# Start-up constants of the attention operand `stack`: zero and one fills split by half between VectorE and GpSimd, new semaphores, and renumbered waits on `s_const`

A Trainium2 kernel in raw Bass, reviewed for correctness before it was run.

## The reference

~~~python
import numpy as np
import jax
import jax.numpy as jnp
def _softmax(x, axis=-1):
    return jax.nn.softmax(x, axis=axis)
def _gelu(x):
    return jax.nn.gelu(x, approximate=True)
def _silu(x):
    return jax.nn.silu(x)
def _sigmoid(x):
    return jax.nn.sigmoid(x)
def _layernorm(x, axis=-1, eps=1e-05):
    m = jnp.mean(x, axis=axis, keepdims=True)
    v = jnp.var(x, axis=axis, keepdims=True)
    return (x - m) / jnp.sqrt(v + eps)
def _scatter_add(tgt, idx, src, axis=0):
    return tgt.at[idx].add(src)
def _segment_sum(src, seg, n):
    return jax.ops.segment_sum(src, seg, n)
kernel_name = 'mk_hybrid_d1_jaxref_r8_db9910'
def setup_inputs(seed: int=0):
    np.random.seed(seed)
    _w = jnp.asarray
    def _L0_attn_a_setup():
        import jax, jax.numpy as jnp
        import numpy as np
        D_MODEL = 256
        NUM_HEADS = 16
        DK = D_MODEL // NUM_HEADS
        key = jax.random.key(seed)
        kx, kq, kk, kv, ko = jax.random.split(key, 5)
        s = 1.0 / np.sqrt(D_MODEL)
        return {'x': jax.random.normal(kx, (4, 256, D_MODEL), dtype=jnp.float32), 'Wq': jax.random.normal(kq, (D_MODEL, D_MODEL), dtype=jnp.float32) * s, 'Wk': jax.random.normal(kk, (D_MODEL, D_MODEL), dtype=jnp.float32) * s, 'Wv': jax.random.normal(kv, (D_MODEL, D_MODEL), dtype=jnp.float32) * s, 'Wo': jax.random.normal(ko, (D_MODEL, D_MODEL), dtype=jnp.float32) * s}
    _L0_attn_a_in = _L0_attn_a_setup()
    def _L0_attn_b_setup():
        import jax, jax.numpy as jnp
        import numpy as np
        B, L, H, NH = (2, 256, 256, 16)
        K = H // NH
        EPS = 1e-05
        SCALE = K ** (-0.5)
        def _gla(q, k, v, g):
            def step(S, xs):
                q_t, k_t, v_t, g_t = xs
                S = jnp.exp(g_t)[:, :, None] * S + k_t[:, :, None] * v_t[:, None, :]
                o_t = jnp.einsum('bk,bkv->bv', q_t, S)
                return (S, o_t)
            S0 = jnp.zeros((q.shape[0], q.shape[2], v.shape[2]), dtype=q.dtype)
            xs = (jnp.swapaxes(q, 0, 1), jnp.swapaxes(k, 0, 1), jnp.swapaxes(v, 0, 1), jnp.swapaxes(g, 0, 1))
            _, o = jax.lax.scan(step, S0, xs)
            return jnp.swapaxes(o, 0, 1)
        key = jax.random.key(seed)
        k0, k1, k2, k3, k4 = jax.random.split(key, 5)
        std = 0.02
        return {'hidden_states': jax.random.normal(k0, (B, L, H), dtype=jnp.float32), 'Wq': jax.random.normal(k1, (K, H), dtype=jnp.float32) * std, 'Wk': jax.random.normal(k2, (K, H), dtype=jnp.float32) * std, 'Wog': jax.random.normal(k3, (H, H), dtype=jnp.float32) * std, 'Wig': jax.random.normal(k4, (H, H), dtype=jnp.float32) * std, 'g_weight': jnp.ones((H,), dtype=jnp.float32)}
    _L0_attn_b_in = _L0_attn_b_setup()
    def _L0_ffn_setup():
        import jax, jax.numpy as jnp
        import numpy as np
        HIDDEN = 256
        INTER = 1024
        COMPRESSION = 128.9
        def _n_ctrl(out_size, in_size):
            return max(16, int(out_size * in_size / COMPRESSION))
        def _catmull_rom_grid(n_ctrl, n_samples):
            t = np.linspace(0.0, n_ctrl - 1.0, n_samples, dtype=np.float64)
            i = np.clip(np.floor(t).astype(np.int64), 0, n_ctrl - 2)
            f = (t - i).astype(np.float32)
            idx = np.stack([np.clip(i + k, 0, n_ctrl - 1) for k in (-1, 0, 1, 2)], axis=0)
            return (jnp.asarray(idx.astype(np.int32)), jnp.asarray(f))
        def spline_reconstruct(control_points, out_size, in_size):
            n = out_size * in_size
            idx, f = _catmull_rom_grid(control_points.shape[0], n)
            p0, p1, p2, p3 = (control_points[idx[0]], control_points[idx[1]], control_points[idx[2]], control_points[idx[3]])
            f2 = f * f
            f3 = f2 * f
            w = 0.5 * (2.0 * p1 + (p2 - p0) * f + (2.0 * p0 - 5.0 * p1 + 4.0 * p2 - p3) * f2 + (3.0 * p1 - p0 - 3.0 * p2 + p3) * f3)
            return w.reshape(out_size, in_size)
        key = jax.random.key(seed)
        k0, k1, k2, k3 = jax.random.split(key, 4)
        hidden_states = jax.random.normal(k0, (4, 256, HIDDEN), dtype=jnp.float32)
        gate_cp = jax.random.normal(k1, (_n_ctrl(INTER, HIDDEN),), dtype=jnp.float32) * 0.02
        up_cp = jax.random.normal(k2, (_n_ctrl(INTER, HIDDEN),), dtype=jnp.float32) * 0.02
        down_cp = jax.random.normal(k3, (_n_ctrl(HIDDEN, INTER),), dtype=jnp.float32) * 0.02
        return {'hidden_states': hidden_states, 'gate_cp': gate_cp, 'up_cp': up_cp, 'down_cp': down_cp}
    _L0_ffn_in = _L0_ffn_setup()
    _d = {'L0_attn_a_x': _L0_attn_a_in['x'], 'L0_attn_a_Wq': _L0_attn_a_in['Wq'], 'L0_attn_a_Wk': _L0_attn_a_in['Wk'], 'L0_attn_a_Wv': _L0_attn_a_in['Wv'], 'L0_attn_a_Wo': _L0_attn_a_in['Wo'], 'L0_attn_b_Wq': _L0_attn_b_in['Wq'], 'L0_attn_b_Wk': _L0_attn_b_in['Wk'], 'L0_attn_b_Wog': _L0_attn_b_in['Wog'], 'L0_attn_b_Wig': _L0_attn_b_in['Wig'], 'L0_attn_b_g_weight': _L0_attn_b_in['g_weight'], 'L0_ffn_gate_cp': _L0_ffn_in['gate_cp'], 'L0_ffn_up_cp': _L0_ffn_in['up_cp'], 'L0_ffn_down_cp': _L0_ffn_in['down_cp']}
    _x0 = _d['L0_attn_a_x']
    _d['L0_attn_a_x'] = jax.random.normal(jax.random.fold_in(jax.random.key(seed), 1), (16, 256, 256), dtype=_x0.dtype)
    del _x0
    return _d
def reference(L0_attn_a_x, L0_attn_a_Wq, L0_attn_a_Wk, L0_attn_a_Wv, L0_attn_a_Wo, L0_attn_b_Wq, L0_attn_b_Wk, L0_attn_b_Wog, L0_attn_b_Wig, L0_attn_b_g_weight, L0_ffn_gate_cp, L0_ffn_up_cp, L0_ffn_down_cp):
    def _L0_attn_a_ref(x, Wq, Wk, Wv, Wo):
        import jax, jax.numpy as jnp
        import numpy as np
        D_MODEL = 256
        NUM_HEADS = 16
        DK = D_MODEL // NUM_HEADS
        B, S, D = x.shape
        H, dk = (NUM_HEADS, DK)
        q = (x @ Wq.T).reshape(B, S, H, dk).transpose(0, 2, 1, 3)
        k = (x @ Wk.T).reshape(B, S, H, dk).transpose(0, 2, 1, 3)
        v = (x @ Wv.T).reshape(B, S, H, dk).transpose(0, 2, 1, 3)
        scores = jnp.einsum('bhqd,bhkd->bhqk', q, k) / jnp.sqrt(jnp.float32(dk))
        causal = jnp.tril(jnp.ones((S, S), dtype=bool))
        scores = jnp.where(causal, scores, jnp.finfo(scores.dtype).min)
        probs = jax.nn.softmax(scores, axis=-1)
        attn = jnp.einsum('bhqk,bhkd->bhqd', probs, v)
        attn = attn.transpose(0, 2, 1, 3).reshape(B, S, D)
        return attn @ Wo.T
    def _L0_attn_b_ref(hidden_states, Wq, Wk, Wog, Wig, g_weight):
        import jax, jax.numpy as jnp
        import numpy as np
        B, L, H, NH = (2, 256, 256, 16)
        K = H // NH
        EPS = 1e-05
        SCALE = K ** (-0.5)
        def _gla(q, k, v, g):
            def step(S, xs):
                q_t, k_t, v_t, g_t = xs
                S = jnp.exp(g_t)[:, :, None] * S + k_t[:, :, None] * v_t[:, None, :]
                o_t = jnp.einsum('bk,bkv->bv', q_t, S)
                return (S, o_t)
            S0 = jnp.zeros((q.shape[0], q.shape[2], v.shape[2]), dtype=q.dtype)
            xs = (jnp.swapaxes(q, 0, 1), jnp.swapaxes(k, 0, 1), jnp.swapaxes(v, 0, 1), jnp.swapaxes(g, 0, 1))
            _, o = jax.lax.scan(step, S0, xs)
            return jnp.swapaxes(o, 0, 1)
        x = hidden_states
        q = x @ Wq.T
        k_sig = jax.nn.sigmoid(x @ Wk.T)
        q = jax.nn.silu(q) * SCALE
        gf = jax.nn.log_sigmoid(-k_sig)
        o = _gla(q, k_sig, x, gf)
        go = o @ Wog.T + x @ Wig.T
        rms = o * jax.lax.rsqrt(jnp.mean(o * o, axis=-1, keepdims=True) + EPS) * g_weight
        return rms * go * jax.nn.sigmoid(go)
    def _L0_ffn_ref(hidden_states, gate_cp, up_cp, down_cp):
        import jax, jax.numpy as jnp
        import numpy as np
        HIDDEN = 256
        INTER = 1024
        COMPRESSION = 128.9
        def _n_ctrl(out_size, in_size):
            return max(16, int(out_size * in_size / COMPRESSION))
        def _catmull_rom_grid(n_ctrl, n_samples):
            t = np.linspace(0.0, n_ctrl - 1.0, n_samples, dtype=np.float64)
            i = np.clip(np.floor(t).astype(np.int64), 0, n_ctrl - 2)
            f = (t - i).astype(np.float32)
            idx = np.stack([np.clip(i + k, 0, n_ctrl - 1) for k in (-1, 0, 1, 2)], axis=0)
            return (jnp.asarray(idx.astype(np.int32)), jnp.asarray(f))
        def spline_reconstruct(control_points, out_size, in_size):
            n = out_size * in_size
            idx, f = _catmull_rom_grid(control_points.shape[0], n)
            p0, p1, p2, p3 = (control_points[idx[0]], control_points[idx[1]], control_points[idx[2]], control_points[idx[3]])
            f2 = f * f
            f3 = f2 * f
            w = 0.5 * (2.0 * p1 + (p2 - p0) * f + (2.0 * p0 - 5.0 * p1 + 4.0 * p2 - p3) * f2 + (3.0 * p1 - p0 - 3.0 * p2 + p3) * f3)
            return w.reshape(out_size, in_size)
        gate_w = spline_reconstruct(gate_cp, INTER, HIDDEN)
        up_w = spline_reconstruct(up_cp, INTER, HIDDEN)
        down_w = spline_reconstruct(down_cp, HIDDEN, INTER)
        gate = jnp.einsum('bsh,ih->bsi', hidden_states, gate_w)
        up = jnp.einsum('bsh,ih->bsi', hidden_states, up_w)
        inter = jax.nn.silu(gate) * up
        return jnp.einsum('bsi,hi->bsh', inter, down_w)
    x = L0_attn_a_x
    x = x + _L0_attn_a_ref(_layernorm(x, axis=-1), L0_attn_a_Wq, L0_attn_a_Wk, L0_attn_a_Wv, L0_attn_a_Wo)
    x = x + _L0_ffn_ref(_layernorm(x, axis=-1), L0_ffn_gate_cp, L0_ffn_up_cp, L0_ffn_down_cp)
    x = x + _L0_attn_b_ref(_layernorm(x, axis=-1), L0_attn_b_Wq, L0_attn_b_Wk, L0_attn_b_Wog, L0_attn_b_Wig, L0_attn_b_g_weight)
    x = x + _L0_ffn_ref(_layernorm(x, axis=-1), L0_ffn_gate_cp, L0_ffn_up_cp, L0_ffn_down_cp)
    return x
_drawn_inputs = setup_inputs
def setup_inputs(seed=0):
    import zlib
    import numpy as np
    out = dict(_drawn_inputs(seed))
    spreads = {'L0_attn_b_g_weight': (1.0, 0.2)}
    factors = {'L0_attn_b_Wog': 2.934}
    for name, (base, spread) in spreads.items():
        noise = np.random.default_rng([zlib.crc32(name.encode()), seed]).standard_normal(out[name].shape)
        drawn = base * np.exp(spread * noise) if base else spread * noise
        out[name] = jnp.asarray(drawn.astype(out[name].dtype))
    for name, factor in factors.items():
        out[name] = (out[name] * factor).astype(out[name].dtype)
    return out
~~~

## The kernel before

This version passed the check below.

Parts that the change does not touch are left out, as marked.

~~~python
from contextlib import ExitStack
import numpy as np
import concourse.bass as bass
from concourse import mybir
ACT = mybir.ActivationFunctionType
ALU = mybir.AluOpType
AX = mybir.AxisListType
F32 = mybir.dt.float32
F32R = mybir.dt.float32r
BF16 = mybir.dt.bfloat16
P = 128
B = 16
S = 256
D = 256
NT = B * S // P
TB = S // P
CT = D // P
H = 16
DK = D // H
HH = 8
NP = H // 2
EPS = 1e-5
NEG = -3.0e38
INTER = 1024
MT = INTER // P
N_CTRL = 2033
WIN = 6
FRONT = 2
BACK = 3
N_CP = FRONT + N_CTRL + BACK
KG = 16
NG = 7
GR = NG * KG
GROW = 2.0 ** 60
BIG = 3.0e38
LEAD = 2
K_S = 65
K_ST = 67
ZROW = 64
MROW = 65
class Signals:
    pass
def spline_basis():
# ... lines 44 to 52 left out
    ]
    rows = np.arange(n) // D
    base = 127 * (rows // 64) + 2 * (rows % 64) - FRONT
    phi = np.zeros((n, WIN))
    for k in range(4):
# ... lines 58 to 81 left out
def build(nc, x, a_wq, a_wk, a_wv, a_wo, b_wq, b_wk, b_wog, b_wig, g_weight, cps, phi, windows, out):
    outer = ExitStack()
    with outer:
        def sb(name, shape, dt, where=outer):
            return where.enter_context(nc.sbuf_tensor(name, shape, dt))
        sems = {}
        def sem(name):
            sems[name] = outer.enter_context(nc.semaphore(name))
            return sems[name]
        bank = [outer.enter_context(nc.psum_tensor(f"bank{n}", [P, 512], F32)) for n in range(4)]
        pair_a = outer.enter_context(nc.psum_tensor("pair_a", [P, 2, 512], F32))
        pair_b = outer.enter_context(nc.psum_tensor("pair_b", [P, 2, 512], F32))
        bank_t, bank_p, bank_o, bank_y = bank
        prep_bank = bank + [pair_a[:, 0], pair_a[:, 1], pair_b[:, 0], pair_b[:, 1]]
        X = sb("X", [P, NT, D], F32)
# ... lines 97 to 111 left out
        with ExitStack() as at:
# ... lines 113 to 120 left out
            stage = sb("stage", [P, 2, 4, S], F32R, at)
            stack = sb("stack", [K_ST, 2, 2, 2, HH, S], F32R, at)
            V = sb("V", [P, 2, TB, H, 32], F32, at)
            mx = sb("mx", [P, 2, HH, 3], F32, at)
# ... lines 125 to 147 left out
            gw_row = sb("gw_row", [P, D], F32, ft)
            win = sb("win", [GR, 6, S], F32, ft)
            gx_hi = sb("gx_hi", [P, 2, TB, D], F32R, ft)
            gx_lo = sb("gx_lo", [P, 2, TB, D], F32R, ft)
            gT_hi = sb("gT_hi", [P, 2, CT, S], F32R, ft)
            gT_lo = sb("gT_lo", [P, 2, CT, S], F32R, ft)
            qk_hi = sb("qk_hi", [GR, 2, S], F32R, ft)
            qk_lo = sb("qk_lo", [GR, 2, S], F32R, ft)
            am_hi = sb("am_hi", [P, TB, S], F32R, ft)
            am_lo = sb("am_lo", [P, TB, S], F32R, ft)
            goT_hi = sb("goT_hi", [P, CT, S], F32R, ft)
            goT_lo = sb("goT_lo", [P, CT, S], F32R, ft)
            junk = sb("junk", [P, D], F32, ft)
            ssq = sb("ssq", [P, TB], F32, ft)
            vs = sb("vs", [P, TB], F32, ft)
            rr = sb("rr", [P, TB], F32, ft)
        row = iter(range(3 * MT))
        def gwork(n, parts=P):
            r = next(row)
            for _ in range(n - 1):
                next(row)
            return spline[0:parts, r:r + n, :]
        gx, am, rms, gsig, gout, gmul = (gwork(2) for _ in range(6))
        sig, qk = gwork(2, GR), gwork(2, GR)
        dec, qsig, kwn, dq, dk, qsil, fq, fk = (gwork(1, GR)[:, 0] for _ in range(8))
        heads = nc.dram_tensor("heads", [2, 2, 4, HH, DK, S], F32, kind="Internal").ap()
        s_x = [sem(f"x_loaded{n}") for n in range(3)]
        s_w = sem("weights_loaded")
        s_cp = sem("control_points_loaded")
        s_ident = sem("ident_made")
        s_const = sem("constants_made")
        s_prep_ps, s_prep_hi, s_prep_lo = sem("prep_turned"), sem("prep_high"), sem("prep_low")
        s_fturn, s_fhi, s_flo = sem("spline_turned"), sem("spline_high"), sem("spline_low")
        s_gc, s_gload = sem("gla_constants_made"), sem("gla_constants_loaded")
        per = {}
        def counted(name, n):
            s = sem(name)
            per[s.name] = n
            return s
        a_bn, a_mv, a_ve = counted("a_bn", 2), counted("a_mv", 2), counted("a_ve", 1)
        a_xn = counted("a_xn", 2)
        a_xl = counted("a_xl", 1)
        a_qkl = counted("a_qkl", 2)
        a_mx = counted("a_mx", NP)
        a_m = counted("a_m", 4)
        a_mh, a_ml = counted("a_mh", 2), counted("a_ml", 2)
        a_rd, a_at = counted("a_rd", 2), counted("a_at", 2)
        a_atl = counted("a_atl", 1)
        a_res = counted("a_res", 1)
        by_dve = [a_bn, a_mv, a_ve, a_xn, a_xl, a_qkl, a_mx, a_m, a_mh, a_ml, a_rd, a_at, a_atl, a_res]
        a_rs, a_pm = counted("a_rs", 1), counted("a_pm", NP)
        a_sp4 = counted("a_spl", 9)
        by_pool = [a_rs, a_pm, a_sp4]
        a_xh, a_qkh = counted("a_xh", 1), counted("a_qkh", 2)
        a_v, a_e = counted("a_v", 1), counted("a_e", NP)
        a_o, a_ath = counted("a_o", 2), counted("a_ath", 1)
        a_pr = counted("a_pr", 3)
        by_act = [a_pr, a_xh, a_qkh, a_v, a_e, a_o, a_ath]
        a_xT, a_qkp, a_vp = counted("a_xT", 1), counted("a_qkp", 2), counted("a_vp", 1)
        a_sp, a_mT, a_stp = counted("a_sp", NP), counted("a_mT", 2), counted("a_stp", NP)
        a_pv, a_ot, a_atT, a_y = counted("a_pv", NP), counted("a_ot", 2), counted("a_atT", 1), counted("a_y", 1)
        by_pe = [a_xT, a_qkp, a_vp, a_sp, a_mT, a_stp, a_pv, a_ot, a_atT, a_y]
        N_STACK = 4
# ... lines 211 to 213 left out
        a_phi = counted("a_phi", 16)
        passed_dve, passed_pool = sem("passed_dve"), sem("passed_pool")
        passed_act, passed_sp = sem("passed_act"), sem("passed_sp")
        s_out = sem("out_stored")
        def ffn_semaphores(tag):
            f = Signals()
# ... lines 220 to 255 left out
        def mm3(pe, dst, l_hi, l_lo, r_hi, r_lo, first, last):
            pe.matmul(dst, l_hi, r_hi, start=first, stop=False)
            pe.matmul(dst, l_hi, r_lo, start=False, stop=False)
            return pe.matmul(dst, l_lo, r_hi, start=False, stop=last)
        phi_t = phi.rearrange("j p (m c) -> j p m c", m=WIN)
        x_t = x.rearrange("b (t p) c -> p (b t) c", p=P)
        out_t = out.rearrange("b (t p) c -> p (b t) c", p=P)
        bank_y4 = bank_y[:, :].rearrange("p (t h w) -> p t h w", t=TB, h=HH)
        def run_periods(eng, period):
            period(0, 0, 0, prev=False)
            period(1, 0, 1)
            with eng.Fori(1, B // 2 - 2) as j:
                period(2 * j, j, 0)
                period(2 * j + 1, j, 1)
            period(B - 4, B // 2 - 2, 0)
            period(B - 3, B // 2 - 2, 1, nxt3=False)
            period(B - 2, B // 2 - 1, 0, nxt2=False, nxt3=False)
            period(B - 1, B // 2 - 1, 1, nxt=False, nxt2=False, nxt3=False)
        PAIRS = B // 2
        def run_pairs(period):
            def run(eng):
                period(0, 0, prev=False)
                with eng.Fori(0, PAIRS // 2 - 1) as j:
                    period(2 * j + 1, 1)
                    period(2 * j + 2, 0)
                period(PAIRS - 1, 1, nxt=False)
            return run
        def run_gla(eng, period):
            period(0, 0, prev=False)
            with eng.Fori(0, B // 2 - 2) as j:
                period(2 * j + 1, 1)
                period(2 * j + 2, 0)
            period(B - 3, 1)
            period(B - 2, 0, nxt2=False)
            period(B - 1, 1, nxt2=False, nxt=False)
            period(B, 0, nxt2=False, nxt=False, cur=False)
        def turned_down(t):
            return t.rearrange("p (c x q) -> p c q x", c=CT, q=4)
        block = outer.enter_context(nc.Block())
        @block.sync
        def _(sp):
# ... lines 297 to 300 left out
                sp.dma_start(bnat[:, n, :], w).then_inc(s_w, 16)
            sp.dma_start(X[:, TB:2 * TB, :], x_t[:, TB:2 * TB, :]).then_inc(s_x[1], 16)
            sp.dma_start(basis[:, 0], phi_t[0, :, :, 0:P]).then_inc(a_phi, 16)
            for w in range(3):
                for half in range(2):
                    window = bass.AP(tensor=cps.tensor, offset=w * N_CP + 127 * half,
                                     ap=[[2, 64], [254, MT], [1, WIN]])
                    sp.dma_start(cpw[64 * half:64 * half + 64, w], window).then_inc(s_cp, 16)
            sp.dma_start(X[:, 2 * TB:, :], x_t[:, 2 * TB:, :]).then_inc(s_x[2], 16)
            lead(sp, a_stk + a_md + a_wr + [a_phi])
            def stack_half(b, u, h, after_use=True):
                sp.wait_ge(a_qkh, upto(a_qkh, b, h + 1))
                sp.sem_inc(passed_sp, 1)
                sp.wait_ge(a_qkl, upto(a_qkl, b, h + 1))
                sp.sem_inc(passed_sp, 1)
                if after_use:
                    sp.wait_ge(a_stp, upto(a_stp, b - 2, 4 * h + 4))
                sp.dma_start(heads[u, h].rearrange("n h d t -> (h d) n t"),
                             stage[:, h].bitcast(F32)).then_inc(a_wr[h], 16)
                sp.wait_ge(a_wr[h], upto(a_wr[h], b, 16))
                for r in range(2):
                    sp.dma_start(stack[DK * r:DK * r + DK, u, h].bitcast(F32),
                                 heads[u, h, 2 * r:2 * r + 2].rearrange("n h d t -> d (n h) t")).then_inc(a_stk[h], 16)
                for n in range(2):
                    sp.dma_start(stack[2 * DK:3 * DK, u, h, n].bitcast(F32),
                                 heads[u, h, 3 * n].rearrange("h d t -> d h t")).then_inc(a_stk[h], 16)
            def max_rows(b, u, h):
                sp.wait_ge(a_ml, upto(a_ml, b, h + 1))
                for n in range(2):
                    sp.dma_start(stack[MROW + n:MROW + n + 1, u, h, 0, :, :].bitcast(F32),
                                 mrow[:, h, n, :].bitcast(F32)).then_inc(a_md[h], 16)
            sp.wait_ge(s_const, 3)
            for b in range(2):
                stack_half(b, b, 0, False)
                stack_half(b, b, 1, False)
            max_rows(0, 0, 0)
            def period(b, j, u, prev=True, nxt=True, nxt2=True, nxt3=True):
                max_rows(b, u, 1)
                if nxt:
                    sp.wait_ge(a_sp4, upto(a_sp4, b - 1, 9))
                    sp.sem_inc(passed_sp, 1)
                    tile = j + u
                    sp.dma_start(basis[:, 1 - u], phi_t[bass.ds(tile, 1), :, :, (1 - u) * P:(1 - u) * P + P]
                                 .rearrange("j p m c -> (j p) m c")).then_inc(a_phi, 16)
                if nxt2:
                    stack_half(b + 2, u, 0)
                if nxt:
                    max_rows(b + 1, 1 - u, 0)
                if nxt2:
                    stack_half(b + 2, u, 1)
            run_periods(sp, period)
            sp.wait_ge(s_fturn, 1)
            sp.dma_start(gw_row[:, :], g_weight.rearrange("(o c) -> o c", o=1).to_broadcast([P, D])
                         ).then_inc(s_gload, 16)
            sp.dma_start(win[:, :, :], windows).then_inc(s_gload, 16)
            with sp.Fori(0, PAIRS) as g:
                sp.wait_ge(f2.res, upto(f2.res, g, 2))
                sp.dma_start(out_t[:, bass.ds(2 * TB * g, 2 * TB), :],
                             X[:, bass.ds(2 * TB * g, 2 * TB), :]).then_inc(s_out, 16)
            sp.wait_ge(s_out, 16 * PAIRS)
        @block.gpsimd
        def _(pool):
            pool.memset(ident[:, :], 0.0).then_inc(s_ident, 1)
            pool.wait_ge(s_ident, 1)
            pool.affine_select(out=ident[:, :], in_=ident[:, :], compare_op=ALU.not_equal, fill=1.0, base=0,
                               pattern=[[-1, P]], channel_multiplier=1).then_inc(s_ident, 1)
            lead(pool, by_pool + f1.pool + f2.pool + g_.pool)
            pool.wait_ge(s_ident, 2)
            pool.memset(stack[64:K_ST, :, :, 0].bitcast(F32), 0.0).then_inc(s_const, 1)
            pool.memset(stack[64:K_ST, :, :, 1].bitcast(F32), 1.0).then_inc(s_const, 1)
            pool.wait_ge(s_const, 2)
            pool.memset(stack[32:64].bitcast(F32), 0.0).then_inc(s_const, 1)
            pool.wait_ge(s_const, 3)
            pool.memset(causal_neg[:, :, :], 0.0).then_inc(s_const, 1)
            pool.memset(half_neg[:, :, :], -0.5).then_inc(s_const, 1)
            pool.memset(V[:, :, :, :, DK:DK + 1], 1.0).then_inc(s_const, 1)
            pool.memset(V[:, :, :, :, DK + 1:32], 0.0).then_inc(s_const, 1)
            pool.wait_ge(s_const, 7)
            pool.affine_select(out=causal_neg[:, :, :], in_=causal_neg[:, :, :], compare_op=ALU.is_ge,
                               fill=NEG, base=0, pattern=[[0, 2], [-1, P]],
                               channel_multiplier=1).then_inc(s_const, 1)
            pool.wait_ge(s_ident, 2)
            pool.tensor_copy(ident16[:, :], ident[:, :]).then_inc(s_const, 1)
            def rstd(b, u):
                pool.wait_ge(a_ve, upto(a_ve, b, 1))
                pool.tensor_tensor(rs[:, u, :], ve[:, u, :], half_neg[:, 0, :], ALU.pow).then_inc(a_rs, 1)
            def mask(b, p):
                pool.wait_ge(a_e, upto(a_e, b, p + 1))
                pool.sem_inc(passed_pool, 1)
                diag = prob[:, p % 2, :, 0:2 * P].rearrange("p h (t q) -> p h t q", t=2)
                pool.affine_select(out=diag, in_=diag, compare_op=ALU.is_ge, fill=0.0, base=0,
                                   pattern=[[0, 2], [0, 2], [1, P]], channel_multiplier=-1).then_inc(a_pm, 1)
            def spline_rows(b, j, u, w):
                steps = 3 * w
                pool.wait_ge(a_pr, upto(a_pr, b, w + 1))
                pool.tensor_tensor(prod[:, 0:3], prod[:, 0:3], prod[:, 3:6], ALU.add).then_inc(a_sp4, 1)
                pool.wait_ge(a_sp4, upto(a_sp4, b, steps + 1))
                pool.tensor_tensor(prod[:, 0], prod[:, 0], prod[:, 1], ALU.add).then_inc(a_sp4, 1)
                pool.wait_ge(a_sp4, upto(a_sp4, b, steps + 2))
                pool.sem_inc(passed_pool, 1)
                pool.tensor_tensor(spline[:, bass.ds(MT * w + j, 1), P * u:P * u + P], prod[:, 0:1],
                                   prod[:, 2:3], ALU.add).then_inc(a_sp4, 1)
            rstd(0, 0)
            rstd(1, 1)
            rstd(2, 0)
            pool.wait_ge(s_prep_lo, 7)
            def period(b, j, u, prev=True, nxt=True, nxt2=True, nxt3=True):
                for p in range(NP):
                    mask(b, p)
                    if p == 4 and nxt3:
                        rstd(b + 3, 1 - u)
                    if p in (2, 4, 7):
                        spline_rows(b, j, u, p // 3)
            run_periods(pool, period)
            def ffn(f):
# ... lines 416 to 468 left out
                        g_residual(n - 1)
                run_gla(pool, period)
            pool.wait_ge(s_fturn, 1)
            pool.memset(causal01[:, :, :], 1.0).then_inc(s_gc, 1)
            pool.wait_ge(s_gc, 1)
            pool.affine_select(out=causal01[:, 0, 0:P], in_=causal01[:, 0, 0:P], compare_op=ALU.is_ge, fill=0.0,
                               base=0, pattern=[[1, P]], channel_multiplier=-1).then_inc(s_gc, 1)
            pool.affine_select(out=causal01[:, 1, :], in_=causal01[:, 1, :], compare_op=ALU.is_ge, fill=0.0,
                               base=-P, pattern=[[1, S]], channel_multiplier=-1).then_inc(s_gc, 1)
            pool.wait_ge(s_flo, 3 * MT // 2)
            pool.memset(dk[:, S - 1:S], 0.0).then_inc(s_gc, 1)
            ffn(f1)
            gla()
            ffn(f2)
        @block.tensor
        def _(pe):
            lead(pe, by_pe + f1.pe + f2.pe + g_.pe)
            pe.wait_ge(s_ident, 2)
            pe.wait_ge(s_w, 16 * 8)
            for n in range(6):
                dst = prep_bank[n][:, :].rearrange("p (c o) -> p c o", c=CT)
                for o in range(CT):
                    for c in range(CT):
                        t = pe.transpose(dst[:, c, P * o:P * o + P], wnat[:, n, o, P * c:P * c + P], ident[:, :])
                t.then_inc(s_prep_ps, 1)
            for n in range(2):
                for c in range(CT):
                    t = pe.transpose(prep_bank[6][:, KG * (2 * n + c):KG * (2 * n + c) + KG],
                                     bnat[:, n, P * c:P * c + P], ident[0:KG, 0:KG])
            t.then_inc(s_prep_ps, 1)
            pe.wait_ge(s_prep_lo, 7)
            pe.wait_ge(s_const, 9)
            def turn_x(b, u):
                pe.wait_ge(a_xn, upto(a_xn, b, 2))
                for c in range(CT):
                    for t in range(TB):
                        i = pe.transpose(bank_t[:, S * c + P * t:S * c + P * t + P], xn[:, t, P * c:P * c + P], ident[:, :])
                i.then_inc(a_xT, 1)
            def proj_qk(b, u, h):
                for n, w in enumerate((wq, wk)):
                    for c in range(CT):
                        cols = slice(P * h, P * h + P)
                        i = mm3(pe, bank_p[:, S * n:S * n + S], w[0][:, c, cols], w[1][:, c, cols],
                                xT_hi[:, u, c, :], xT_lo[:, u, c, :], c == 0, c == CT - 1)
                i.then_inc(a_qkp, 1)
            def proj_v(b, u):
                for t in range(TB):
                    for c in range(CT):
                        tok = slice(P * t, P * t + P)
                        i = mm3(pe, bank_y[:, D * t:D * t + D], xT_hi[:, u, c, tok], xT_lo[:, u, c, tok],
                                wv[0][:, c, :], wv[1][:, c, :], c == 0, c == CT - 1)
                i.then_inc(a_vp, 1)
            def scores(b, u, p):
                h = p // 4
                if p % 4 == 0:
                    pe.wait_ge(a_stk[h], upto(a_stk[h], b, 16 * N_STACK))
                pe.wait_ge(a_mx, upto(a_mx, b, p))
                for n in range(2):
                    hd = (2 * p + n) % HH
                    for t, at_col in ((1, 0), (0, S)):
                        pe.matmul(pair_b[:, n, at_col:at_col + S], stack[0:K_S, u, h, 0, hd, P * t:P * t + P],
                                  stack[0:K_S, u, h, 1, hd, :], start=(t == 1), stop=False)
                    i = pe.matmul(pair_b[:, n, P:3 * P], ident16[:, :],
                                  causal_neg[:, :, :].rearrange("p a b -> p (a b)"), start=False, stop=True)
                i.then_inc(a_sp, 1)
            def turn_max(b, h):
# ... lines 535 to 538 left out
            def shifted(b, u, p):
# ... lines 540 to 543 left out
                for n in range(2):
                    hd = (2 * p + n) % HH
                    for t, at_col in ((1, 0), (0, S)):
                        i = pe.matmul(pair_a[:, n, at_col:at_col + S], stack[0:K_ST, u, h, 1, hd, P * t:P * t + P],
                                      stack[0:K_ST, u, h, 0, hd, :], start=True, stop=True)
                i.then_inc(a_stp, 1)
            def weigh(b, u, p):
# ... lines 551 to 556 left out
                for n in range(2):
                    at = 32 * ((2 * p + n) % 4)
                    pe.matmul(bank_o[at:at + 32, S * g:S * g + S], V[:, u, 0, 2 * p + n, :],
                              prob[:, p % 2, n, P:3 * P], start=True, stop=False, tile_position=(0, at))
                for n in range(2):
                    at = 32 * ((2 * p + n) % 4)
                    i = pe.matmul(bank_o[at:at + 32, S * g + P:S * g + S], V[:, u, 1, 2 * p + n, :],
                                  prob[:, p % 2, n, 0:P], start=False, stop=True, tile_position=(0, at))
                i.then_inc(a_pv, 1)
            def turn_o(b, h):
                pe.wait_ge(a_o, upto(a_o, b, h + 1))
                for t in range(TB):
                    for g in range(2):
                        i = pe.transpose(bank_y[:, S * t + P * g:S * t + P * g + P], oT[:, h, g, P * t:P * t + P],
                                         ident[:, :])
                i.then_inc(a_ot, 1)
            def turn_att(b):
                pe.wait_ge(a_at, upto(a_at, b, 2))
                for c in range(CT):
                    for t in range(TB):
                        i = pe.transpose(bank_t[:, S * c + P * t:S * c + P * t + P], att[:, t, P * c:P * c + P], ident[:, :])
                i.then_inc(a_atT, 1)
            def proj_out(b):
                pe.wait_ge(a_atl, upto(a_atl, b, 1))
                for t in range(TB):
                    for c in range(CT):
                        tok = slice(P * t, P * t + P)
                        i = mm3(pe, bank_p[:, D * t:D * t + D], attT_hi[:, c, tok], attT_lo[:, c, tok],
                                wo[0][:, c, :], wo[1][:, c, :], c == 0, c == CT - 1)
                i.then_inc(a_y, 1)
            for b in range(2):
                if b:
                    pe.wait_ge(a_xl, upto(a_xl, b - 1, 1))
                turn_x(b, b)
                pe.wait_ge(a_xl, upto(a_xl, b, 1))
                if b:
                    pe.wait_ge(a_qkl, upto(a_qkl, b - 1, 2))
                proj_qk(b, b, 0)
                pe.wait_ge(a_qkl, upto(a_qkl, b, 1))
                proj_qk(b, b, 1)
                if b == 0:
                    proj_v(0, 0)
            for p in range(4):
                scores(0, 0, p)
            turn_max(0, 0)
            for p in range(4, NP):
                scores(0, 0, p)
            def period(b, j, u, prev=True, nxt=True, nxt2=True, nxt3=True):
                for p in range(NP):
                    shifted(b, u, p)
                    if p or prev:
                        weigh(b if p else b - 1, u if p else 1 - u, (p - 1) % NP)
                    if p == 0 and nxt2:
                        pe.wait_ge(a_ml, upto(a_ml, b, 1))
                        turn_x(b + 2, u)
                    if p == 1:
                        if nxt2:
                            pe.wait_ge(a_xl, upto(a_xl, b + 2, 1))
                        else:
                            pe.wait_ge(a_ml, upto(a_ml, b, 1))
                        turn_max(b, 1)
                    if p == 2 and prev:
                        pe.wait_ge(a_at, upto(a_at, b - 1, 1))
                        turn_o(b - 1, 1)
                    if p == 3:
                        if prev:
                            pe.wait_ge(a_ml, upto(a_ml, b, 2))
                            turn_att(b - 1)
                        if nxt2:
                            pe.wait_ge(a_xl, upto(a_xl, b + 2, 1))
                            pe.wait_ge(a_res, upto(a_res, b - 2, 1))
                            pe.wait_ge(a_qkl, upto(a_qkl, b + 1, 2))
                            proj_qk(b + 2, u, 0)
                    if p == 4 and nxt:
# ... lines 631 to 642 left out
                    if p == 6:
                        if nxt:
                            pe.wait_ge(a_v, upto(a_v, b + 1, 1))
                        else:
                            pe.wait_ge(a_at, upto(a_at, b - 1, 2))
                        turn_o(b, 0)
# ... lines 649 to 674 left out
            def ffn(f):
# ... lines 676 to 699 left out
                def period(g, u, prev=True, nxt=True):
                    pe.wait_ge(f.xl, upto(f.xl, g, 2))
                    for m in range(MT):
# ... lines 703 to 705 left out
                        inner(pair_b[:, m % 2, :], wu_hi, wu_lo, u, m).then_inc(f.upp, 1)
                        if m or prev:
                            down(g if m else g - 1, (m - 1) % MT)
                        if m in (4, 5) and nxt:
                            turn_in(g + 1, m - 4)
# ... lines 711 to 739 left out
            def g_gate(n, u, part):
                if part == 0:
                    pe.wait_ge(g_.xl, upto(g_.xl, n, 1))
                    pe.wait_ge(g_.gm, upto(g_.gm, n - 1, 1))
                else:
                    pe.wait_ge(g_.gol, upto(g_.gol, n, 1))
                for t in range(TB):
                    for c in range(CT):
                        tok = slice(P * t, P * t + P)
                        dst = pair_b[:, 1, D * t:D * t + D]
                        if part == 0:
                            i = mm3(pe, dst, gT_hi[:, u, c, tok], gT_lo[:, u, c, tok], wig[0][:, c, :],
                                    wig[1][:, c, :], t == 0 and c == 0, False)
                        else:
                            i = mm3(pe, dst, goT_hi[:, c, tok], goT_lo[:, c, tok], wog[0][:, c, :],
                                    wog[1][:, c, :], False, t == TB - 1 and c == CT - 1)
                i.then_inc(g_.go if part else g_.go1, 1)
            def g_output(n, u):
                pe.wait_ge(g_.aml, upto(g_.aml, n, 1))
# ... lines 759 to 797 left out
        def _(act):
# ... lines 799 to 824 left out
                act.wait_ge(a_pv, upto(a_pv, b - 2, NP))
                act.activation(V[:, u, :, :, 0:DK], bank_y[:, :].rearrange("p (t h w) -> p t h w", t=TB, h=H),
                               ACT.Copy).then_inc(a_v, 1)
            def exps(b, p):
                act.wait_ge(a_stp, upto(a_stp, b, p + 1))
                act.wait_ge(a_pv, upto(a_pv, b, p - 1))
                act.activation(prob[:, p % 2], pair_a[:, :, P:4 * P], ACT.Exp,
                               scale=DK ** -0.5).then_inc(a_e, 1)
            def copy_o(b, h):
                act.wait_ge(a_pv, upto(a_pv, b, 4 * h + 4))
                act.wait_ge(a_ot, upto(a_ot, b - 1, h + 1))
                act.activation(oT[:, h], bank_o[:, :].rearrange("p (g t) -> p g t", g=2),
                               ACT.Copy).then_inc(a_o, 1)
            def copy_att(b):
                act.wait_ge(a_atT, upto(a_atT, b, 1))
                act.wait_ge(a_y, upto(a_y, b - 1, 1))
                act.activation(attT_hi[:, :, :], bank_t[:, :].rearrange("p (c t) -> p c t", c=CT),
                               ACT.Copy).then_inc(a_ath, 1)
            def weigh_points(b, j, u, w, second):
                if second:
                    points = range(3, WIN)
                else:
                    points = range(3)
                    if w == 0:
                        act.wait_ge(a_phi, upto(a_phi, b, 16))
                    act.wait_ge(a_sp4, upto(a_sp4, b, 3 * w))
                    act.sem_inc(passed_act, 1)
                for m in points:
                    i = act.activation(prod[:, m], basis[:, u, m], ACT.Copy, scale=cpw[:, w, bass.ds(j, 1), m])
                if second:
                    i.then_inc(a_pr, 1)
            act.wait_ge(s_const, 7)
            for b in range(2):
                copy_xT(b, b, False)
                copy_qk(b, 0, b > 0)
                copy_qk(b, 1, b > 0)
                if b == 0:
                    copy_v(0, 0)
            def period(b, j, u, prev=True, nxt=True, nxt2=True, nxt3=True):
                for p in range(NP):
                    exps(b, p)
                    if p in (1, 2, 3, 4, 6, 7):
                        weigh_points(b, j, u, (0, 0, 0, 1, 1, 2, 2, 2)[p], p in (2, 4, 7))
                    if p == 0:
                        if prev:
                            copy_o(b - 1, 1)
                        if nxt2:
                            copy_xT(b + 2, u)
                    if p == 3:
                        if prev:
                            copy_att(b - 1)
                        if nxt2:
                            copy_qk(b + 2, 0)
                    if p == 4:
                        copy_o(b, 0)
                        if nxt:
                            copy_v(b + 1, 1 - u)
                    if p == 5 and nxt2:
                        copy_qk(b + 2, 1)
            act.wait_ge(s_cp, 96)
            run_periods(act, period)
            copy_o(B - 1, 1)
            copy_att(B - 1)
            def split_spline():
                for n in range(3 * MT // 2):
                    act.wait_ge(s_fturn, n + 1)
                    src = prep_bank[n % 8][:, :]
                    if n < MT:
                        dst = (wg_hi, wu_hi)[n // 4][:, :, 2 * P * (n % 4):2 * P * (n % 4) + 2 * P]
                        act.activation(dst, src.rearrange("p (c o) -> p c o", c=CT), ACT.Copy).then_inc(s_fhi, 1)
                    else:
                        cols = slice(64 * (n - MT), 64 * (n - MT) + 64)
                        for c in range(CT):
# ... lines 898 to 950 left out
            def g_squares(n):
                act.wait_ge(g_.ot, upto(g_.ot, n, 1))
                act.wait_ge(g_.vs, upto(g_.vs, n - 1, 1))
                for t in range(TB):
                    if t:
                        act.wait_ge(g_.sq, upto(g_.sq, n, 1))
                    else:
                        act.wait_ge(g_.sq, upto(g_.sq, n - 1, 2))
                    act.activation(junk[:, :], pair_b[:, 0, D * t:D * t + D], ACT.Square,
# ... lines 960 to 967 left out
                act.wait_ge(g_.go, upto(g_.go, n, 1))
                act.wait_ge(g_.gm, upto(g_.gm, n - 1, 1))
                act.activation(gsig, pair_b[:, 1, :].rearrange("p (t c) -> p t c", t=TB),
                               ACT.Sigmoid).then_inc(g_.gs, 1)
            def gla():
                g_high_turned(0, 0)
                g_high_x(0, 0)
                g_sigmoids(0)
                def period(n, u, prev=True, cur=True, nxt=True, nxt2=True):
                    if prev:
                        g_high_am(n - 1)
                    if nxt:
                        g_high_turned(n + 1, 1 - u)
                    if prev:
                        g_high_out(n - 1)
                        g_squares(n - 1)
                    if cur:
                        g_high_qk(n)
                    if nxt:
                        g_high_x(n + 1, 1 - u)
                        g_sigmoids(n + 1)
                    if prev:
                        g_normalise(n - 1)
                        g_gate_sigmoid(n - 1)
                run_gla(act, period)
            split_spline()
            ffn(f1)
            gla()
            ffn(f2)
        @block.vector
        def _(dve):
            lead(dve, by_dve + f1.dve + f2.dve + g_.dve)
            def stats(b, u):
                for t in range(TB):
                    dve.bn_stats(st[:, u, t, :], X[:, bass.ds(TB * b + t, 1), :]).then_inc(a_bn, 1)
                dve.wait_ge(a_bn, upto(a_bn, b, TB))
                dve.sem_inc(passed_dve, 1)
                for t in range(TB):
                    dve.bn_aggr(mv[:, u, t, :], st[:, u, t, :]).then_inc(a_mv, 1)
                dve.wait_ge(a_mv, upto(a_mv, b, 2))
                dve.tensor_scalar(ve[:, u, :], mv[:, u, :, 1], EPS, None, ALU.add).then_inc(a_ve, 1)
            def normalise(b, u):
                dve.wait_ge(a_rs, upto(a_rs, b, 1))
                dve.wait_ge(a_xT, upto(a_xT, b - 1, 1))
                for t in range(TB):
                    dve.tensor_scalar(xn[:, t, :], X[:, bass.ds(TB * b + t, 1), :], mv[:, u, t, 0:1],
                                      rs[:, u, t:t + 1], ALU.subtract, ALU.mult).then_inc(a_xn, 1)
            for n in range(6):
                hi, lo = (wq, wk, wv, wo, wog, wig)[n]
                dve.wait_ge(s_prep_hi, n + 1)
                dve.tensor_tensor(lo[:, :, :], prep_bank[n][:, :].rearrange("p (c o) -> p c o", c=CT),
                                  hi[:, :, :].bitcast(F32), ALU.subtract).then_inc(s_prep_lo, 1)
                if n < 2:
                    dve.wait_ge(s_x[n], 16)
                    stats(n, n)
            dve.wait_ge(s_prep_hi, 6 + NG)
            turned = prep_bank[6][:, 0:4 * KG].rearrange("p (m k) -> p m k", k=KG)
            for g in range(NG):
                cols = slice(KG * g, KG * g + KG)
                i = dve.tensor_tensor(wqk_lo[:, :, :, cols].rearrange("p n c k -> p (n c) k"), turned,
                                      wqk_hi[:, :, :, cols].rearrange("p n c k -> p (n c) k").bitcast(F32),
                                      ALU.subtract)
            i.then_inc(s_prep_lo, 1)
# ... lines 1031 to 1083 left out
            for b in range(2):
                low_xT(b, b, False)
                low_qk(b, 0)
                low_qk(b, 1)
# ... lines 1088 to 1129 left out
            def split_spline():
                for n in range(3 * MT // 2):
                    dve.wait_ge(s_fhi, n + 1)
                    src = prep_bank[n % 8][:, :]
                    if n < MT:
                        cols = slice(2 * P * (n % 4), 2 * P * (n % 4) + 2 * P)
                        hi, lo = ((wg_hi, wg_lo), (wu_hi, wu_lo))[n // 4]
                        i = dve.tensor_tensor(lo[:, :, cols], src.rearrange("p (c o) -> p c o", c=CT),
                                              hi[:, :, cols].bitcast(F32), ALU.subtract)
                    else:
                        cols = slice(64 * (n - MT), 64 * (n - MT) + 64)
                        for c in range(CT):
# ... lines 1142 to 1308 left out
def kernel(**inputs):
# ... lines 1310 to 1320 left out
    arrays["decay_windows"] = decay_windows()
    nc = bacc.Bacc("TRN2", target_bir_lowering=False, num_devices=1)
    args = [nc.dram_tensor(n, a.shape, mybir.dt.from_np(a.dtype), kind="ExternalInput").ap()
            for n, a in arrays.items()]
    result = nc.dram_tensor("result", (B, S, D), F32, kind="ExternalOutput").ap()
# ... lines 1326 to 1328 left out
~~~

## The change

The change shortens the start of the kernel by splitting the constant fill of `stack` into its four (u, h) quarters. Each quarter is zeroed whole and then gets ones in rows 64 to 66 of its second operand. VectorE fills the quarter that is needed first, and GpSimd fills the other three after its remaining constants. The sync engine waits for each quarter just before its first load, and TensorE waits for the mask constants only when the first scores need them.

~~~diff
--- before.py
+++ after.py
@@ -175,8 +175,9 @@
         s_w = sem("weights_loaded")
         s_cp = sem("control_points_loaded")
         s_ident = sem("ident_made")
         s_const = sem("constants_made")
+        s_stack, s_stack0 = sem("stack_rows_set"), sem("stack_first_rows_set")
         s_prep_ps, s_prep_hi, s_prep_lo = sem("prep_turned"), sem("prep_high"), sem("prep_low")
         s_fturn, s_fhi, s_flo = sem("spline_turned"), sem("spline_high"), sem("spline_low")
         s_gc, s_gload = sem("gla_constants_made"), sem("gla_constants_loaded")
         per = {}
@@ -328,12 +329,15 @@
                 sp.wait_ge(a_ml, upto(a_ml, b, h + 1))
                 for n in range(2):
                     sp.dma_start(stack[MROW + n:MROW + n + 1, u, h, 0, :, :].bitcast(F32),
                                  mrow[:, h, n, :].bitcast(F32)).then_inc(a_md[h], 16)
-            sp.wait_ge(s_const, 3)
             for b in range(2):
-                stack_half(b, b, 0, False)
-                stack_half(b, b, 1, False)
+                for h in range(2):
+                    if b or h:
+                        sp.wait_ge(s_stack, 4 * b + 2 * h)
+                    else:
+                        sp.wait_ge(s_stack0, 2)
+                    stack_half(b, b, h, False)
             max_rows(0, 0, 0)
             def period(b, j, u, prev=True, nxt=True, nxt2=True, nxt3=True):
                 max_rows(b, u, 1)
                 if nxt:
@@ -364,24 +368,25 @@
             pool.wait_ge(s_ident, 1)
             pool.affine_select(out=ident[:, :], in_=ident[:, :], compare_op=ALU.not_equal, fill=1.0, base=0,
                                pattern=[[-1, P]], channel_multiplier=1).then_inc(s_ident, 1)
             lead(pool, by_pool + f1.pool + f2.pool + g_.pool)
-            pool.wait_ge(s_ident, 2)
-            pool.memset(stack[64:K_ST, :, :, 0].bitcast(F32), 0.0).then_inc(s_const, 1)
-            pool.memset(stack[64:K_ST, :, :, 1].bitcast(F32), 1.0).then_inc(s_const, 1)
-            pool.wait_ge(s_const, 2)
-            pool.memset(stack[32:64].bitcast(F32), 0.0).then_inc(s_const, 1)
-            pool.wait_ge(s_const, 3)
             pool.memset(causal_neg[:, :, :], 0.0).then_inc(s_const, 1)
             pool.memset(half_neg[:, :, :], -0.5).then_inc(s_const, 1)
             pool.memset(V[:, :, :, :, DK:DK + 1], 1.0).then_inc(s_const, 1)
             pool.memset(V[:, :, :, :, DK + 1:32], 0.0).then_inc(s_const, 1)
-            pool.wait_ge(s_const, 7)
+            pool.wait_ge(s_const, 4)
             pool.affine_select(out=causal_neg[:, :, :], in_=causal_neg[:, :, :], compare_op=ALU.is_ge,
                                fill=NEG, base=0, pattern=[[0, 2], [-1, P]],
                                channel_multiplier=1).then_inc(s_const, 1)
             pool.wait_ge(s_ident, 2)
             pool.tensor_copy(ident16[:, :], ident[:, :]).then_inc(s_const, 1)
+            for u in range(2):
+                for h in range(2):
+                    if u or h:
+                        rows = stack[:, u, h].bitcast(F32)
+                        pool.memset(rows, 0.0).then_inc(s_stack, 1)
+                        pool.wait_ge(s_stack, 4 * u + 2 * h - 1)
+                        pool.memset(rows[64:K_ST, 1], 1.0).then_inc(s_stack, 1)
             def rstd(b, u):
                 pool.wait_ge(a_ve, upto(a_ve, b, 1))
                 pool.tensor_tensor(rs[:, u, :], ve[:, u, :], half_neg[:, 0, :], ALU.pow).then_inc(a_rs, 1)
             def mask(b, p):
@@ -496,9 +501,8 @@
                     t = pe.transpose(prep_bank[6][:, KG * (2 * n + c):KG * (2 * n + c) + KG],
                                      bnat[:, n, P * c:P * c + P], ident[0:KG, 0:KG])
             t.then_inc(s_prep_ps, 1)
             pe.wait_ge(s_prep_lo, 7)
-            pe.wait_ge(s_const, 9)
             def turn_x(b, u):
                 pe.wait_ge(a_xn, upto(a_xn, b, 2))
                 for c in range(CT):
                     for t in range(TB):
@@ -595,8 +599,9 @@
                 pe.wait_ge(a_qkl, upto(a_qkl, b, 1))
                 proj_qk(b, b, 1)
                 if b == 0:
                     proj_v(0, 0)
+            pe.wait_ge(s_const, 6)
             for p in range(4):
                 scores(0, 0, p)
             turn_max(0, 0)
             for p in range(4, NP):
@@ -852,9 +857,9 @@
                 for m in points:
                     i = act.activation(prod[:, m], basis[:, u, m], ACT.Copy, scale=cpw[:, w, bass.ds(j, 1), m])
                 if second:
                     i.then_inc(a_pr, 1)
-            act.wait_ge(s_const, 7)
+            act.wait_ge(s_const, 4)
             for b in range(2):
                 copy_xT(b, b, False)
                 copy_qk(b, 0, b > 0)
                 copy_qk(b, 1, b > 0)
@@ -995,8 +1000,12 @@
             gla()
             ffn(f2)
         @block.vector
         def _(dve):
+            rows = stack[:, 0, 0].bitcast(F32)
+            dve.memset(rows, 0.0).then_inc(s_stack0, 1)
+            dve.wait_ge(s_stack0, 1)
+            dve.memset(rows[64:K_ST, 1], 1.0).then_inc(s_stack0, 1)
             lead(dve, by_dve + f1.dve + f2.dve + g_.dve)
             def stats(b, u):
                 for t in range(TB):
                     dve.bn_stats(st[:, u, t, :], X[:, bass.ds(TB * b + t, 1), :]).then_inc(a_bn, 1)
~~~

## The check

The check is the build for the chip, then a run in the instruction-level simulator with its race detector on. The run must end, and the outputs must be finite and agree with the reference within bounds. The ways it can end:

A. it passes
B. a data race: two accesses to the same memory (SBUF, PSUM or DRAM) that nothing orders, a PSUM bank conflict among them
C. a semaphore race: a wait that different increments can meet, or an increment or clear that is not ordered with a wait and can change what the wait sees
D. deadlock or hang: instructions wait on each other for ever, whether the build finds the cycle, the simulator stops, or the run times out
E. NaN or inf turns up in an output or on the way
F. wrong values: finite, but they differ from the reference by more than the check allows
G. a read of memory that was never written or still holds another tile's data, or an access out of bounds
H. the build refuses the kernel: no space, an operand or instruction that the hardware rules do not allow, or a check of the builder such as low-precision accumulation
I. the chip stops the program with an error

## The review, before the run

**Contents of `stack`.** The tensor is `[67, 2, 2, 2, 8, 256]`.
- The old fills gave rows 32–63 zero, rows 64–66 of n=0 zero, and rows 64–66 of n=1 one.
- The new fills zero `stack[:, u, h]` (67 × 2 × 8 × 256) and then write 1.0 to `rows[64:K_ST, 1]`. Those rows end the same, and rows 0–31 are now zeroed too.
- The loads then write rows 0–31, rows 32–47 and, through `max_rows`, rows 65–66 of n=0. Rows 48–63 stay zero and row 64 keeps 0 and 1. No row read through `K_S` or `K_ST` is left unwritten.

**Operand rules.** The fills start at partition 0 (67 rows) and 64 (3 rows), through the same F32 bitcast of an F32R tensor that the old fills used. This is legal.

**Count on `s_stack`.** GpSimd visits (0,1), (1,0), (1,1).
- The zero fills bring the count to 1, 3, 5. The self-waits `4 * u + 2 * h - 1` are 1, 3, 5. The one-fills bring it to 2, 4, 6.
- The sync engine waits `4 * b + 2 * h` = 2, 4, 6. All match.
- `s_stack0` goes to 1, is waited at 1, goes to 2, and is waited at 2. This matches.

**Can another increment meet the wait for 2?** The zero fill of (1,0) is issued with no wait after the one-fill of (0,1). Both come from the one GpSimd queue, and the intermediate wait relies on their increments landing in order. The passing kernel already relies on this. `rstd(0, 0)` and `rstd(1, 1)` raise `a_rs` back to back while VectorE waits per batch, and ACT raises `s_fhi` in the same way. The two fills touch disjoint bytes.

**Fill against fill.** Zeros and ones of one quarter overlap, and a completed wait stands between them on both engines. VectorE's quarter (0,0) is disjoint from GpSimd's three.

**Fill against DMA.** Zeroing rows 0–47 now overlaps the destinations in `stack_half`. Each first use follows the matching wait in sync-engine program order. `max_rows(0, 0, 0)` comes after the wait for 6, and every later use also follows.

**Fill against TensorE.** `scores` waits on `a_stk[h]`. Those DMAs were issued after the fill wait, so row 64 is ordered transitively.

**Count on `s_const`.** Four memsets, one `affine_select` and one `tensor_copy` make 6.
- GpSimd waits 4 before the select, so ACT's wait for 4 cannot be met by a later increment. It covers both `V` fills and `half_neg`, as the old 7 did.
- TensorE's 6 is the final value, the old 9 less the three removed fills. A left-out wait on the old numbers would hang, but nothing shown suggests one.

**Moved TensorE wait.** Before it now run `turn_x`, `proj_qk` and `proj_v`. They use `ident` (`pe.wait_ge(s_ident, 2)`), the weights and banks (`s_prep_lo`), and their own semaphores. `ident16` and `causal_neg` appear first in `scores`, after the wait. `V` is read in `weigh`, later still.

**Dropped GpSimd wait on `s_ident`.** The next instructions do not touch `ident`. The wait is still present before `tensor_copy(ident16...)`.

**Deadlock.** VectorE's fills depend on nothing. GpSimd's fills depend only on its own counts and come before `rstd`. The chain rstd → normalise → turn_x → copies → `stack_half` never leads back to them. Moving VectorE's `lead` after its fills only delays counts that others wait for.

**Least trusted place.** It is the newly zeroed partitions 0–31 of `stack`, since the allocations are left out. A preparation buffer aliased there, such as the 16-row `bnat`, would be overwritten. Anything full-height like `wnat` would already have collided with the old fill of rows 32–66. The `pool.wait_ge(s_prep_lo, 7)` just before the periods that write `spline` and `prob` suggests that preparation data, if it shares space, shares one of those. This closes the suspicion well, though not completely.

**Numerics.** The values are identical.

Chances: A 89%, B 4%, C 2%, D 2%, E 0.5%, F 1%, G 0.5%, H 1%, I 0%.

Forecast: A.

## The result

The version failed with a data race.

~~~text
RaceCondition: Serialization hazard (Pool instruction with Q7 core 0 writing SBUF partitions 64-79 then Pool instruction with Q7 core 4 writing SBUF partitions 64-79): the earlier instruction is Pool instruction #15 and engine Pool is only synchronized with Pool instructions through #14 when the current instruction issues; two Q7 cores both reading, or both writing, the same 16 SBUF partitions at the same time can corrupt data and hang the Pool engine (seen on trn2 hardware). Make the Pool engine wait for the earlier instruction's completion before it issues the current one.
Earlier instruction:
I-464 :  PL Memset wait:S[stack_rows_set]>=1 out=[dt.float32@stack_set+1054720:[[16384, 3], [1, 2048]]] mode=Const constant=1065353216  update:S[stack_rows_set]++1
Current instruction:
I-465 :  PL Memset out=[dt.float32@stack_set+8192:[[16384, 67], [1, 4096]]] mode=Const constant=0  update:S[stack_rows_set]++1
~~~

## The repair

A later version passed the same check. Against the failing version:

~~~diff
--- before.py
+++ after.py
@@ -373,25 +373,18 @@
             pool.memset(half_neg[:, :, :], -0.5).then_inc(s_const, 1)
             pool.memset(V[:, :, :, :, DK:DK + 1], 1.0).then_inc(s_const, 1)
             pool.memset(V[:, :, :, :, DK + 1:32], 0.0).then_inc(s_const, 1)
             pool.wait_ge(s_const, 4)
             pool.affine_select(out=causal_neg[:, :, :], in_=causal_neg[:, :, :], compare_op=ALU.is_ge,
                                fill=NEG, base=0, pattern=[[0, 2], [-1, P]],
                                channel_multiplier=1).then_inc(s_const, 1)
             pool.wait_ge(s_ident, 2)
             pool.tensor_copy(ident16[:, :], ident[:, :]).then_inc(s_const, 1)
-            for u in range(2):
-                for h in range(2):
-                    if u or h:
-                        rows = stack[:, u, h].bitcast(F32)
-                        pool.memset(rows, 0.0).then_inc(s_stack, 1)
-                        pool.wait_ge(s_stack, 4 * u + 2 * h - 1)
-                        pool.memset(rows[64:K_ST, 1], 1.0).then_inc(s_stack, 1)
             def rstd(b, u):
                 pool.wait_ge(a_ve, upto(a_ve, b, 1))
                 pool.tensor_tensor(rs[:, u, :], ve[:, u, :], half_neg[:, 0, :], ALU.pow).then_inc(a_rs, 1)
             def mask(b, p):
                 pool.wait_ge(a_e, upto(a_e, b, p + 1))
                 pool.sem_inc(passed_pool, 1)
                 diag = prob[:, p % 2, :, 0:2 * P].rearrange("p h (t q) -> p h t q", t=2)
                 pool.affine_select(out=diag, in_=diag, compare_op=ALU.is_ge, fill=0.0, base=0,
                                    pattern=[[0, 2], [0, 2], [1, P]], channel_multiplier=-1).then_inc(a_pm, 1)
@@ -399,20 +392,29 @@
                 steps = 3 * w
                 pool.wait_ge(a_pr, upto(a_pr, b, w + 1))
                 pool.tensor_tensor(prod[:, 0:3], prod[:, 0:3], prod[:, 3:6], ALU.add).then_inc(a_sp4, 1)
                 pool.wait_ge(a_sp4, upto(a_sp4, b, steps + 1))
                 pool.tensor_tensor(prod[:, 0], prod[:, 0], prod[:, 1], ALU.add).then_inc(a_sp4, 1)
                 pool.wait_ge(a_sp4, upto(a_sp4, b, steps + 2))
                 pool.sem_inc(passed_pool, 1)
                 pool.tensor_tensor(spline[:, bass.ds(MT * w + j, 1), P * u:P * u + P], prod[:, 0:1],
                                    prod[:, 2:3], ALU.add).then_inc(a_sp4, 1)
+            def stack_rows(u, h, n):
+                rows = stack[:, u, h].bitcast(F32)
+                pool.memset(rows, 0.0).then_inc(s_stack, 1)
+                pool.wait_ge(s_stack, 2 * n - 1)
+                pool.memset(rows[64:K_ST, 1], 1.0).then_inc(s_stack, 1)
+                pool.wait_ge(s_stack, 2 * n)
+            stack_rows(0, 1, 1)
             rstd(0, 0)
+            stack_rows(1, 0, 2)
             rstd(1, 1)
+            stack_rows(1, 1, 3)
             rstd(2, 0)
             pool.wait_ge(s_prep_lo, 7)
             def period(b, j, u, prev=True, nxt=True, nxt2=True, nxt3=True):
                 for p in range(NP):
                     mask(b, p)
                     if p == 4 and nxt3:
                         rstd(b + 3, 1 - u)
                     if p in (2, 4, 7):
                         spline_rows(b, j, u, p // 3)
~~~

## Which parts matter

Each of these was run through the same check:

- only the part of the repair at lines 382 to 388 (from `for u in range(2):`) of the failing version: deadlocked ("DeadlockException: Deadlock detected! / simulate(): machine quiescent with 45 timeline(s) still parked — deadlock: /   core 0 I-1357: parked on DeviceAcquire { device: Engine { engine: PE, component: WAIT_STAGE }, role: OTHER, parts: DeviceParts { mask: 65535, mode: 0 } }")
- only the part of the repair at lines 408 to 410 (from `rstd(0, 0)`) of the failing version: failed with a data race, as before

## Why

**The fault.** In the failing GpSimd loop nothing follows the fill of ones:

`pool.memset(rows, 0.0).then_inc(s_stack, 1)`
`pool.wait_ge(s_stack, 4 * u + 2 * h - 1)`
`pool.memset(rows[64:K_ST, 1], 1.0).then_inc(s_stack, 1)`

The wait orders the ones of a quarter after its own zeros. The next trip then issues its zeros with no wait on those ones.

**Which pair it is.** A partition of `stack` holds 2·2·2·8·256 = 16384 elements, with steps u 8192, h 4096 and n 2048.
- I-464 starts at 1054720 = 64·16384 + 6144, and 6144 = 4096 + 2048. That is partition 64, quarter (0,1), n = 1. Its `wait:S[stack_rows_set]>=1` agrees.
- I-465 starts at 8192 and covers 67 partitions from partition 0. That is the zero fill of quarter (1,0), and it carries no wait.

Within a partition they write elements 6144–8191 and 8192–12287, so the bytes do not meet. The cores do. The message puts Q7 core 0 on partitions 64–79 for the earlier instruction, which starts at partition 64. It puts core 4 there for the later one, which starts at 0. In this pair the 16-partition shares are thus counted from each instruction's start partition.

The GPSIMD reference of the Trainium skill says a core begins the next Pool instruction once its own share is done. A three-partition fill has no work for core 4, so core 4 can start on I-465 while core 0 still writes I-464. The wait for count 1 covered the zeros before I-464 and not I-464 itself, which is the message's "through #14".

The same gap stands after the ones of (1,0). It also stands after the ones of (1,1), where `rstd(0, 0)` follows, if that operation spans the partitions as its `[:, ...]` operands suggest. The run stopped at the first pair.

**Why the earlier version passed.** Its two fills from partition 64 started alike. `pool.wait_ge(s_const, 2)` stood before the fill from 32, and `pool.wait_ge(s_const, 3)` before the next fill from 0. In this start-up code there was a wait at each change of start partition, the deleted `pool.wait_ge(s_ident, 2)` before the first fill from 64 included.

**The repair.** `stack_rows` ends with `pool.wait_ge(s_stack, 2 * n)`. With n = 1, 2, 3 GpSimd waits for 1 and 2, then 3 and 4, then 5 and 6. Each fill of ones has completed before any later Pool instruction, `rstd` included. This is the completion wait the message asks for, so it cures the fault. The sync engine's waits for 2, 4, 6 still match.

**The parts.**
- New calls alone: the old loop stays, and the run fails with the race as before.
- Deletion alone: every increment of `s_stack` is gone. In its start-up loop the sync engine reaches `sp.wait_ge(s_stack, 4 * b + 2 * h)` asking for 2 at b = 0, h = 1. It would be met only by the fills GpSimd issued before its `rstd` calls, now deleted. The loads of that half are never issued. TensorE's `scores` for p = 4, later in its own stream, needs them through `a_stk[h]`. The message names the wait stage of PE for the parked I-1357, but no semaphore, so the link to this wait is inferred.

So both parts are needed together. Interleaving the fills with the `rstd` calls was not tested apart from the trailing wait. The hazard does not call for it. A smaller repair would keep the old loop and add `pool.wait_ge(s_stack, 4 * u + 2 * h)` as its last line (not run).

The VectorE fills, the `s_const` renumbering and TensorE's moved wait are unchanged in the passing version and have nothing to do with the fault.

## On a chip

It may do harm on a chip: the tool message says two Q7 cores writing the same 16 partitions at once can corrupt data and hang the Pool engine, and that this was seen on trn2 hardware. The GPSIMD page supports the overlap, since it says consecutive Pool instructions do not hold the cores back for each other. No run shows this particular pair doing damage.

## The review in hindsight

The review looked at exactly this pair and let it go: "the zero fill of (1,0) is issued with no wait after the one-fill of (0,1)", and then "The two fills touch disjoint bytes." It assumed that disjoint bytes and one in-order queue are enough on GpSimd. It asked whether the increments land in order and whether the bytes meet, but not which Q7 core serves which partitions in each fill.

The GpSimd precedent it cited, `a_rs` raised by back-to-back `rstd` calls, has both operations with the same partition layout. It says nothing about a fill from partition 64 followed by one from partition 0.

The deleted code was the clue. `pool.wait_ge(s_const, 2)` stood between fills of rows 64–66 and rows 32–63, and `pool.wait_ge(s_const, 3)` before fills of other tensors. No byte dependency explains either wait. The GPSIMD page also warns that consecutive Pool instructions are no barrier between cores. It does not state this write-against-write rule, and it gives core k the fixed partitions 16k to 16k+15, which would not predict this clash, so certainty was not available, but 4% for B was too low. The counts of `s_stack` and `s_const` were worked out correctly.

## What to carry to other kernels

When GpSimd instructions with no completion wait between them start at different partitions, check which 16-partition groups each Q7 core reads and which it writes, counted from the start partition, even if the bytes are disjoint. Where two cores both read, or both write, one group, the later instruction needs a wait that covers the earlier one's completion, or an explicit drain, before it. A wait after the first of two steps does not cover the second once a loop comes round or other Pool work follows. Before deleting a Pool wait that no byte dependency explains, compare the start partitions on either side of it.
